# A change to a kernel

A Trainium2 kernel in raw Bass. Each change is traced through the code before it is run; then its result is given, and at the end why.

## The inputs

From the reference program:

~~~python
kernel_name = 'mk_conv_seq_d2_conv_nhwc128_r4_c4fa64'
~~~

The reference program's inputs, by name, type and shape:

~~~text
x: float32 [1, 64, 64, 32]
L0_conv_tm_ln_in_w: float32 [2, 32]
L0_conv_tm_ln_in_b: float32 [2, 32]
L0_conv_tm_ap_w: float32 [2, 32, 32]
L0_conv_tm_ap_b: float32 [2, 32]
L0_conv_tm_ag_w: float32 [2, 32, 32]
L0_conv_tm_ag_b: float32 [2, 32]
L0_conv_tm_bp_w: float32 [2, 32, 32]
L0_conv_tm_bp_b: float32 [2, 32]
L0_conv_tm_bg_w: float32 [2, 32, 32]
L0_conv_tm_bg_b: float32 [2, 32]
L0_conv_tm_g_w: float32 [2, 32, 32]
L0_conv_tm_g_b: float32 [2, 32]
L0_conv_tm_lnout_w: float32 [2, 32]
L0_conv_tm_lnout_b: float32 [2, 32]
L0_conv_tm_zo_w: float32 [2, 32, 32]
L0_conv_tm_zo_b: float32 [2, 32]
L0_conv_ta_ln_w: float32 [2, 32]
L0_conv_ta_ln_b: float32 [2, 32]
L0_conv_ta_q_w: float32 [2, 32, 128]
L0_conv_ta_k_w: float32 [2, 32, 128]
L0_conv_ta_v_w: float32 [2, 32, 128]
L0_conv_ta_b_w: float32 [2, 32, 4]
L0_conv_ta_g_w: float32 [2, 32, 128]
L0_conv_ta_g_b: float32 [2, 128]
L0_conv_ta_o_w: float32 [2, 128, 32]
L0_conv_ta_o_b: float32 [2, 32]
L0_conv_pt_ln_w: float32 [32]
L0_conv_pt_ln_b: float32 [32]
L0_conv_pt_1_w: float32 [32, 128]
L0_conv_pt_1_b: float32 [128]
L0_conv_pt_2_w: float32 [128, 32]
L0_conv_pt_2_b: float32 [32]
L1_conv_w1: float32 [32, 8]
L1_conv_b1: float32 [8]
L1_conv_gamma: float32 [8]
L1_conv_beta: float32 [8]
L1_conv_mean: float32 [8]
L1_conv_var: float32 [8]
L1_conv_w2: float32 [8, 200]
L1_conv_b2: float32 [200]
~~~

## The kernel

This version passes the check below. Parts that the changes do not touch are left out, as marked.

~~~python
from contextlib import ExitStack
import concourse.bass as bass
from concourse import mybir
ALU = mybir.AluOpType
ACT = mybir.ActivationFunctionType
F32 = mybir.dt.float32
F32R = mybir.dt.float32r
AX_X = mybir.AxisListType.X
N = 64
C = 32
GB = 128 // C
RB = N // GB
F = RB * N
HALF = F // 2
HB = RB // 2
H = 4
# ... lines 17 to 19 left out
PAD = KS // 2
# ... lines 21 to 35 left out
TAW = 2 * 128 + GB * H + C
CONST = ("center", "mean", "ident", "bdscale", "pair")
def build_program(nc, z_rows, z_cols, vecs, consts, selrow, tm_w, tm_rows, ta_w, ta_qk, pt_w, inv_w1, inv_w2, out):
    with ExitStack() as ctx:
        def sb(name, cols, dt=F32, parts=128):
            return ctx.enter_context(nc.sbuf_tensor(name, [parts, cols], dt))
# ... lines 42 to 49 stand in the diff
                if name == norm + "_xn":
                    return "ln_xn", 2 * [n for n in NORMS if n not in LN_BIAS_FOLDED].index(norm)
                if name.startswith(norm + "_"):
                    return "ln_" + name[len(norm) + 1:], 2 * NORMS.index(norm)
            for kind in ("tm", "ta"):
# ... lines 55 to 57 left out
        def sig(name):
            name = shared(name)[0]
            if name not in signals:
                signals[name] = ctx.enter_context(nc.semaphore(name))
            return signals[name]
        def at(name, count):
            return shared(name)[1] + count
        psum = ctx.enter_context(nc.psum_tensor("psum", [128, 8 * HALF], F32))
        bank = [psum[:, i * HALF:(i + 1) * HALF] for i in range(8)]
# ... lines 67 to 72 left out
        taw = sb("taw", 2 * TAW)
        ptw = sb("ptw", 4 * 128 + C)
        ivw1 = sb("ivw1", 128)
        def V(name):
            return vec[:, VEC[name]:VEC[name] + 1]
        def K(name):
            i = CONST.index(name)
            return cst[:, 128 * i:128 * i + 128]
        halfgb = sb("halfgb", 4)
        selr = sb("selr", 128, F32R, parts=2)
        rows = sb("rows", 2 * 512, F32R, parts=2)
# ... lines 84 to 103 stand in the diff
        soft = sb("soft", 8 * HALF)
        E_ = [soft[:, i * HALF:(i + 1) * HALF] for i in range(NE)]
        PN = [soft[:, i * HALF:(i + 1) * HALF] for i in (4, 5)]
        PT = [soft[:, i * HALF:(i + 1) * HALF] for i in (6, 7)]
        lnroom = sb("lnroom", 4 * F)
        sq, logv, rstd, xn = [[room[:, i * F:(i + 1) * F] for room in (lnroom, Y)] for i in range(4)]
        x = sb("x", F)
        y = sb("y", F)
        gate = sb("gate", F)
# ... lines 113 to 122 stand in the diff
        brow = y[0:16, :]
        avout = [y[:, i * 256:(i + 1) * 256] for i in range(2)]
        z1T = sb("z1T", F)
        z1R = sb("z1R", F)
        z2R = sb("z2R", F)
        z2T, z4T, z3T = z0R, z0T, z1R
# ... lines 129 to 146 left out
        def half(buf, ch):
            return buf[:, ch * HALF:(ch + 1) * HALF]
        def raw_cols(ap):
            return ap.rearrange("p (n r g) -> p n g r", n=HB, g=GB)
        def sorted_cols(ap):
            return ap.rearrange("p (n g r) -> p n g r", n=HB, g=GB)
        xpad_v = xpad[:, :].rearrange("p (a b) -> p a b", b=PW)
        def window(ch, dr, dn):
            r0 = PAD + HB * ch + dr
            return xpad_v[:, r0:r0 + HB, PAD + dn:PAD + dn + N]
# ... lines 157 to 176 stand in the diff
        SUMS += [(HEAD_SINGLES + 2 * i, HEAD_SINGLES + 2 * i + 1) for i in range(PAIRS)]
        SUMS += [(i,) for i in range(HEAD_SINGLES + 2 * PAIRS, TAPS)]
        def term_of(tap):
# ... lines 180 to 188 stand in the diff
            "tm0_lng": (z0T, xg, 1, (0, 1), (2, 3), "tm0_lnin", "eps5"),
            "tm0_lno": (tB, y, 0, (6, 7), (4, 5), "tm0_lnout", "eps5x16"),
            "tm1_ln": (upd, x, 0, (0, 1), (2, 3), "tm1_lnin", "eps5"),
# ... lines 192 to 200 left out
        def _(sp):
# ... lines 202 to 208 left out
            def relayout(i, name):
                sp.wait_ge(sig(f"{name}_permuted"), at(f"{name}_permuted", 1))
                sp.dma_start(hop[i][:, :], perm[i][:, :]).then_inc(sig(f"{name}_hop"), 16)
                sp.wait_ge(sig(f"{name}_hop"), at(f"{name}_hop", 16))
                for g in range(GB):
                    sp.dma_start(arrive[i][g * C:(g + 1) * C, :].rearrange("c (s f) -> c s f", s=GB),
                                 hop[i][:, g * RB * RB:(g + 1) * RB * RB].rearrange("(s c) f -> c s f", s=GB),
                                 ).then_inc(sig(f"{name}_arrived"), 16)
# ... lines 217 to 239 stand in the diff
            sp.dma_start(xpad_v[C:128, 0:PAD, :], xpad_v[0:128 - C, RB:RB + PAD, :]).then_inc(sig("halo"), 16)
            sp.dma_start(xpad_v[0:128 - C, PAD + RB:PH, :], xpad_v[C:128, PAD:2 * PAD, :]).then_inc(sig("halo"), 16)
            for ch in range(2):
                sp.wait_ge(sig("inv_result"), at("inv_result", ch + 1))
                sp.dma_start(out[:, ch * HALF:(ch + 1) * HALF], half(res, ch)).then_inc(sig("stored"), 16)
            sp.wait_ge(sig("stored"), at("stored", 32))
        @block.gpsimd
        def _(pool):
# ... lines 248 to 258 left out
            def settle(i, name, dst, is_gate=False):
                pool.wait_ge(sig(f"{name}_arrived"), at(f"{name}_arrived", 16 * GB))
                src = arrive[i][:, :].rearrange("p (s r n) -> p r s n", s=GB, n=RB)
# ... lines 262 to 264 left out
                else:
                    op = pool.tensor_copy(dst, src)
                op.then_inc(sig(f"{name}_settled"), 1)
            permute(0, "z1", z1T, "tm0_z")
            permute(1, "gate1", th, "tm1_gtanh")
# ... lines 270 to 296 stand in the diff
            attention("ta1")
            pool.wait_ge(sig("ta1_probs"), at("ta1_probs", TILES))
            pool.memset(xpad[:, :], 0.0).then_inc(sig("xpad_zero"), 1)
# ... lines 300 to 306 left out
        def _(act):
            def squares(name):
                src, dst, sset, cb, vb, w, eps = LN[name]
# ... lines 310 to 312 left out
            def log_variance(name, ch):
                src, dst, sset, cb, vb, w, eps = LN[name]
# ... lines 315 to 324 left out
            def layer_norm(name, then_tanh=True):
                nc.scalar.preload_act_table_set("natural_log_exp_and_others")
                squares(name)
                deviations(name)
                if then_tanh:
                    nc.scalar.preload_act_table_set("exp_and_others")
# ... lines 331 to 347 left out
            def gate_tanh(st, s):
                for ch in range(2):
                    act.wait_ge(sig(f"{st}_gproj"), at(f"{st}_gproj", ch + 1))
                    act.wait_ge(sig("halfgb"), at("halfgb", 1))
                    nc.scalar.activation(half(th, ch), bank[(2, 0)[s] + ch], ACT.Tanh, bias=halfgb[:, s:s + 1],
                                         scale=0.5).then_inc(sig(f"{st}_gtanh"), 1)
# ... lines 354 to 380 left out
            def attention(st, s):
                layer_norm(f"{st}_ln")
                for ch in range(2):
                    act.wait_ge(sig(f"{st}_bproj"), at(f"{st}_bproj", ch + 1))
                    nc.scalar.activation(brow[:, ch * HALF:(ch + 1) * HALF], bank[4 + ch][0:16, :],
                                         ACT.Copy).then_inc(sig(f"{st}_brow"), 1)
                for ch in range(2):
                    for h in (0, 2):
# ... lines 389 to 426 stand in the diff
            attention("ta1", 1)
            layer_norm("pt_ln", False)
            act.wait_ge(sig("folded"), 1)
            for n in range(0, 8, 2):
                act.wait_ge(sig("pt_hproj"), at("pt_hproj", n + 1))
                nc.scalar.activation(hid[n], bank[4 + n % 4], ACT.Relu, bias=folded[:, 2:3]).then_inc(sig("pt_hact"), 1)
            act.wait_ge(sig("bn_ready"), at("bn_ready", 1))
            for ch in range(2):
                act.wait_ge(sig("inv_zproj"), at("inv_zproj", ch + 1))
                nc.scalar.activation(half(zr, ch), bank[2 + ch][:, :], ACT.Relu, bias=bnscale[:, 3:4],
                                     scale=bnscale[:, 2:3]).then_inc(sig("inv_zr"), 1)
# ... lines 438 to 441 left out
        def _(dve):
            def layer_norm(name):
                src, dst, sset, cb, vb, w, eps = LN[name]
                if name in LN_BIAS_FOLDED:
                    for ch in range(2):
                        dve.wait_ge(sig(f"{name}_rstd"), at(f"{name}_rstd", ch + 1))
                        nc.vector.scalar_tensor_tensor(half(dst, ch), bank[cb[ch]], V(w + "_w"), half(rstd[sset], ch),
                                                       ALU.mult, ALU.mult).then_inc(sig(f"{name}_x"), 1)
                    return
                for ch in range(2):
                    dve.wait_ge(sig(f"{name}_rstd"), at(f"{name}_rstd", ch + 1))
                    nc.vector.tensor_tensor(half(xn[sset], ch), bank[cb[ch]][:, :], half(rstd[sset], ch),
                                            ALU.mult).then_inc(sig(f"{name}_xn"), 1)
                    dve.wait_ge(sig(f"{name}_xn"), at(f"{name}_xn", ch + 1))
                    nc.vector.tensor_scalar(half(dst, ch), half(xn[sset], ch), V(w + "_w"), V(w + "_b"),
                                            ALU.mult, ALU.add).then_inc(sig(f"{name}_x"), 1)
# ... lines 458 to 463 left out
            dve.wait_ge(sig("rows_hi"), at("rows_hi", 1))
            nc.vector.scalar_tensor_tensor(rows[:, :], rowhi.bitcast(F32), V("lo_row")[0:2, :], rowraw[:, :],
                                           ALU.mult, ALU.add).then_inc(sig("rows_ready"), 1)
# ... lines 467 to 472 stand in the diff
                                        bank[6 + s][:, :].rearrange("p (h m) -> p h m", h=H),
                                        K("bdscale").unsqueeze(1).broadcast_to([128, H, 128]), ALU.mult).then_inc(sig("wyh_ready"), 1)
            def involution_weights():
                dve.wait_ge(sig("in_ivw2"), at("in_ivw2", 16))
                nc.vector.tensor_copy(w2hi, ivw2raw).then_inc(sig("w2_hi"), 1)
            def other_weights():
                dve.wait_ge(sig("w2_hi"), at("w2_hi", 1))
                nc.vector.scalar_tensor_tensor(w2s[:, :], w2hi.bitcast(F32), V("lo_w"), ivw2raw,
                                               ALU.mult, ALU.add).then_inc(sig("w2_ready"), 1)
            def attention_weights():
                dve.wait_ge(sig("in_taw"), at("in_taw", 16))
# ... lines 484 to 496 stand in the diff
                dve.wait_ge(sig("bn_b"), at("bn_b", 2))
                nc.vector.scalar_tensor_tensor(bnscale[:, 3:4], bnscale[:, 0:1], bnscale[:, 2:3], V("bn_beta"),
                                               ALU.mult, ALU.add).then_inc(sig("bn_ready"), 1)
            def ab_product(st):
                for u in range(8):
                    dve.wait_ge(sig(f"{st}_abtanh"), at(f"{st}_abtanh", u + 1))
                    for i2 in range(2):
                        for ch in range(2):
                            src = slice(64 * i2, 64 * i2 + 64)
                            last = nc.vector.scalar_tensor_tensor(
# ... lines 507 to 511 left out
            def tm_rest(st, s, g, zres, znew, others, weights):
# ... lines 513 to 536 left out
                for ch in range(2):
                    dve.wait_ge(sig(f"{st}_zo"), at(f"{st}_zo", ch + 1))
                    nc.vector.scalar_tensor_tensor(half(upd, ch), bank[6 + ch][:, :], folded[:, s:s + 1], half(g, ch),
                                                   ALU.add, ALU.mult).then_inc(sig(f"{st}_upd"), 1)
                for ch in range(2):
                    dve.wait_ge(sig(f"{st}_upd"), at(f"{st}_upd", ch + 1))
                    nc.vector.tensor_tensor(half(znew, ch), half(upd, ch), half(zres, ch), ALU.add).then_inc(sig(f"{st}_z"), 1)
            ab_product("tm0")
            tm_rest("tm0", 0, gate, z0T, z1T, (), involution_weights)
# ... lines 546 to 567 stand in the diff
                        nc.vector.tensor_copy(half(Y[:, h * F:(h + 1) * F], ch), bank[YBANKS[ch][h]]).then_inc(sig(f"{st}_y_dve"), 1)
                dve.wait_ge(sig(f"{st}_braw"), at(f"{st}_braw", 32))
                nc.vector.tensor_copy(bhi[:, :], braw[:, :]).then_inc(sig(f"{st}_bhi"), 1)
                dve.wait_ge(sig(f"{st}_bhi"), at(f"{st}_bhi", 1))
                for again in range(2):
# ... lines 573 to 589 stand in the diff
                        nc.vector.tensor_reduce(rsum[:, 8 * u:8 * u + 8], E_[u % NE].rearrange("p (a k) -> p a k", k=N),
# ... lines 591 to 620 stand in the diff
                nc.vector.tensor_scalar(hid[n], bank[4 + n % 4], folded[:, 2:3], 0.0, ALU.add, ALU.max).then_inc(sig("pt_hdve"), 1)
            def padded_result(ch):
                dve.wait_ge(sig("xpad_zero"), at("xpad_zero", 1))
                dve.wait_ge(sig("pt_hused"), at("pt_hused", ch + 1))
                nc.vector.scalar_tensor_tensor(window(ch, 0, 0), rows8(bank[ch][:, :]), V("pt_b2"), rows8(half(z4T, ch)),
                                               ALU.add, ALU.add).then_inc(sig("pt_z"), 1)
# ... lines 627 to 655 left out
        def _(pe):
            mm = nc.tensor.matmul
            def keep_warm(b, n, operand=cst):
                for _ in range(n):
                    mm(bank[b][:, 0:256], operand[:, 0:128], operand[:, 0:256], start=True, stop=True, skip_group_check=True)
# ... lines 661 to 675 left out
            def layer_norm(name, waits, warm=None):
                centre(name, waits)
                variance(name)
                if warm is None:
                    warm = WARM_LN - 1 if name in LN_BIAS_FOLDED else WARM_LN
                keep_warm(2 if name.endswith("lno") else 4, warm)
# ... lines 682 to 719 left out
            def triangle_back(st, s, in_gap):
# ... lines 721 to 733 left out
                for n in range(RB):
                    if n == HB:
                        pe.wait_ge(sig("folded"), 1)
                    last = nc.tensor.transpose(bank[2 + n // HB][:, (n % HB) * N:(n % HB + 1) * N],
# ... lines 738 to 761 left out
            def attention(st, s, swap, ln_waits):
                w0 = s * TAW
                layer_norm(f"{st}_ln", ln_waits)
                pe.wait_ge(sig("in_taw"), at("in_taw", 16))
                for ch in range(2):
                    pe.wait_ge(sig(f"{st}_ln_x"), at(f"{st}_ln_x", ch + 1))
                    mm(bank[4 + ch][0:16, :], taw[:, w0 + 256:w0 + 272], half(x, ch), start=True, stop=True).then_inc(sig(f"{st}_bproj"), 1)
                for ch in range(2):
                    for h in range(H):
                        if ch == 1 and YBANKS[ch][h] >= 4:
# ... lines 772 to 874 stand in the diff
                    pe.wait_ge(sig("pt_ln_x"), at("pt_ln_x", n // 4 + 1))
                    if n >= 4:
                        pe.wait_ge(sig("pt_hdve" if n % 2 else "pt_hact"), (n - 4) // 2 + 1)
                    mm(bank[4 + n % 4], ptw[:, (n % 4) * 128:(n % 4 + 1) * 128], half(x, n // 4), start=True, stop=True,
                       ).then_inc(sig("pt_hproj"), 1)
            def second_layer(ch):
                pe.wait_ge(sig("pt_hact"), 2 * ch + 2)
                pe.wait_ge(sig("pt_hdve"), 2 * ch + 2)
                for g in range(GB):
                    last = mm(bank[ch][C * g:C * g + C, :], ptw[:, 512:512 + C], hid[4 * ch + g], start=True, stop=True,
                              skip_group_check=True)
# ... lines 886 to 898 left out
            LAG = 2
            kern = 0
            for j in range(len(SUMS) + LAG):
                while kern < TAPS and (j >= len(SUMS) or kern <= SUMS[j][-1]):
# ... lines 903 to 905 left out
                    for ch in range(2):
                        pe.wait_ge(sig("inv_zst"), ch + 1)
                        last = mm(half(kern_banks(kern), ch), w2s[:, p * 128:(p + 1) * 128], half(zst, ch), start=True, stop=True)
# ... lines 909 to 964 left out
    pair = (p[:, None] % N == p[None, :] % N).astype(f4)
# ... lines 966 to 1003 left out
        args.append(nc.dram_tensor(name, v.shape, F32, kind="ExternalInput").ap())
# ... lines 1005 to 1008 left out
~~~

## The check

Each version is built for the chip and then run in the instruction-level simulator with its race detector on. The run must end, and the outputs must be finite and agree with the reference within bounds. A version can fail by a data race, a semaphore race, a deadlock, NaN or inf, wrong values, a read of memory that it has not written, or a refusal by the build. The simulator fills memory that was never written with NaN and refuses most reads of bytes that still belong to an earlier tile.

## Change 1, to the kernel above

~~~diff
--- before.py
+++ after.py
@@ -42,8 +42,8 @@
         signals = {}
         NORMS = ("tm0_ln", "tm0_lng", "tm0_lno", "tm1_ln", "tm1_lno", "ta0_ln", "ta1_ln", "pt_ln")
         RAISES = {"abproj": 8, "abtanh": 8, "ab": 8, "t": 4, "tB_act": 1, "tB_dve": 1, "bhi": 1, "braw": 32, "bias_hop": 16,
-                  "yproj": 8, "y_act": 4, "y_dve": 4, "fill": 16, "fill_act": 16, "opened": 8, "xhi": 1, "xlo": 1, "xstacked": 16 * GB * 4}
-        RAISES.update({k: 16 for k in ("scores", "max", "shifted", "exp", "sum", "rinv", "probs", "ptrans", "PT", "av", "og")})
+                  "yproj": 8, "y_act": 4, "y_dve": 4, "vproj": 8, "v_act": 4, "v_dve": 4, "gates": 8, "g_act": 8, "opened": 8, "znew": 4}
+        RAISES.update({k: 16 for k in ("scores", "max", "lowered", "exp", "sum", "rinv", "probs", "ptrans", "PT", "av", "og")})
         RAISES["avout"] = 15
         def shared(name):
             for norm in NORMS:
@@ -84,20 +84,19 @@
         pairr = sb("pairr", 128, F32R)
         wyh = sb("wyh", 2 * H * 128)
         wohalf = sb("wohalf", 2 * C)
-        wvg = sb("wvg", 2 * 256, F32R)
+        identr = sb("identr", 128, F32R)
         bnscale = sb("bnscale", 4)
         folded = sb("folded", 3)
         w2s = sb("w2s", TAPS * 128, F32R)
-        xstack = sb("xstack", GB * F, F32R)
         Y = sb("Y", H * F)
-        xbd = sb("xbd", RB * 128)
+        ab = sb("ab", RB * 128)
         vals = sb("vals", 8 * HALF)
         gth = sb("gth", GB * F)
         og = sb("og", GB * F)
         braw = sb("braw", H * N)
         bhi = sb("bhi", H * N, F32R)
         bst = sb("bst", 2 * H * N, F32R)
-        mx = sb("mx", 16 * 8)
+        mx = sb("mx", 16 * 8, F32R)
         rsum = sb("rsum", 16 * 8)
         rinv = sb("rinv", 16 * 8)
         NE = 4
@@ -113,10 +112,7 @@
         gateR = sb("gateR", F)
         th = sb("th", F)
         xg = gateR
-        xhi, xlo = th[:, :].bitcast(F32R), gateR[:, :].bitcast(F32R)
-        wvghi = xstack[:, 0:512]
         abth = soft[:, 4 * HALF:5 * HALF]
-        ab = xbd
         tP = og[0:64, 0:2 * F]
         tB = og[:, 2 * F:3 * F]
         upd = og[:, 3 * F:4 * F]
@@ -157,20 +153,23 @@
         def rows8(ap):
             return ap.rearrange("p (a b) -> p a b", b=N)
         TILES = 16
-        LAG_P, LAG_A = 3, 4
+        LAG_T, LAG_A, LAG_G, LAG_OUT = 3, 4, 5, 6
+        QUADS = 4
         def tile_of(t):
-            return t // 8, 2 * (t % 8)
+            return t // GB, t % GB
         YBANKS = ((2, 3, 6, 7), (0, 1, 4, 5))
-        FILL_STEPS = ((), (), (), ("v0", "g0"), ("v1", "g2"), ("v2",), ("v3", "g1"), ("v4", "g3"), ("v5",),
-                      ("v6", "g4"), ("v7", "g6"), ("g5",), ("g7",))
-        OUT_PARTS = {True: ((0, 2, 0, RB, 8), (2, GB, 0, HB, 12), (2, GB, HB, RB, TILES)),
-                     False: ((0, 2, 0, HB, 4), (0, 2, HB, RB, 8), (2, GB, 0, HB, 12), (2, GB, HB, RB, TILES))}
-        OUT_STEPS = {True: (16, 18, None), False: (16, 17, 18, None)}
-        FILL = [k for step in FILL_STEPS for k in step]
-        def filled(kind):
-            return FILL.index(kind) + 1
-        def opened(kind):
-            return [k for k in FILL if k[0] == "g"].index(kind) + 1
+        VBANKS = ((2, 3, 6, 7), (0, 1, 4, 5))
+        GBANKS = ((2, 3, 6, 7), (4, 5, 6, 7))
+        T_BANK, OUT_BANK, AV_BANK = 4, 5, 6
+        def value_block(m, g, i2):
+            return ((m // 2) * GB + g) * HALF + ((m % 2) * 2 + i2) * 128
+        def av_pairs():
+            return psum[:, AV_BANK * HALF:(AV_BANK + 2) * HALF].rearrange("p (a f) -> p a f", a=2)[:, :, 0:128].rearrange(
+                "p a (i q) -> p a i q", i=2)
+        def rows_of(buf, m):
+            return buf[:, 4 * m * N:4 * (m + 1) * N]
+        def cols_of(buf, m):
+            return buf.rearrange("p (n r) -> p n r", r=RB)[:, :, 4 * m:4 * m + 4]
         TAP_ORDER = sorted(range(TAPS), key=lambda p: (p % KS != PAD, p))
         HEAD_SINGLES, PAIRS = 1, 12
         SUMS = [(i,) for i in range(HEAD_SINGLES)]
@@ -180,9 +179,7 @@
             return [tap in taps for taps in SUMS].index(True)
         def kern_banks(i):
             return psum[:, (2 + 2 * (i % 3)) * HALF:(4 + 2 * (i % 3)) * HALF]
-        WARM_START, WARM_LN, WARM_HOP, WARM_HEAD = 3, 5, 4, 1
-        WARM_TAIL, WARM_END = (0, 0, 0, 0), 2
-        WARM_STEP = [1 if t in (3, 4) else 0 for t in range(TILES + LAG_P)]
+        WARM_START, WARM_LN = 3, 5
         WARM_TRIANGLE, WARM_KERNEL = 2, 4
         LN = {
             "tm0_ln": (z0R, x, 0, (0, 1), (2, 3), "tm0_lnin", "eps5"),
@@ -217,23 +214,13 @@
             relayout(0, "z1")
             relayout(1, "gate1")
             relayout(2, "z2")
-            def stack(st, parts, blocks=range(GB)):
-                for part in parts:
-                    src, ready = (xhi, "xhi") if part < 2 else (xlo, "xlo")
-                    sp.wait_ge(sig(f"{st}_{ready}"), at(f"{st}_{ready}", 1))
-                    for g in blocks:
-                        sp.dma_start(xstack[part * C:(part + 1) * C, g * F:(g + 1) * F].bitcast(F32),
-                                     src[g * C:(g + 1) * C, :].bitcast(F32)).then_inc(sig(f"{st}_xstacked"), 16)
             def attention(st, s):
-                stack(st, (0,), (0, 1))
                 sp.wait_ge(sig(f"{st}_brow"), at(f"{st}_brow", 2))
                 sp.dma_start(bias_hop[s][:, :], brow).then_inc(sig(f"{st}_bias_hop"), 16)
-                stack(st, (0,), (2, 3))
                 sp.wait_ge(sig(f"{st}_bias_hop"), at(f"{st}_bias_hop", 16))
                 for part in range(2):
                     sp.dma_start(braw[part * N:(part + 1) * N, :].rearrange("q (h k) -> q h k", h=H),
                                  bias_hop[s].rearrange("(h g) (r k) -> (g r) h k", h=H, k=N)).then_inc(sig(f"{st}_braw"), 16)
-                stack(st, (1, 2, 3))
             attention("ta0", 0)
             attention("ta1", 1)
             sp.wait_ge(sig("pt_z"), at("pt_z", 2))
@@ -270,27 +257,33 @@
             settle(0, "z1", z1R)
             settle(1, "gate1", gateR, is_gate=True)
             def attention(st):
-                for t in range(TILES + LAG_A):
-                    if t < TILES:
-                        pool.wait_ge(sig(f"{st}_rinv"), at(f"{st}_rinv", t + 1))
-                        if t >= 2:
-                            pool.wait_ge(sig(f"{st}_ptrans"), at(f"{st}_ptrans", t - 1))
+                def opened(ch):
+                    for g in range(GB):
+                        pool.wait_ge(sig(f"{st}_g_act"), at(f"{st}_g_act", GB * ch + g + 1))
+                        part = gth[:, g * F + ch * HALF:g * F + (ch + 1) * HALF]
+                        pool.tensor_scalar(part, part, 1.0, 1.0, ALU.mult, ALU.add).then_inc(sig(f"{st}_opened"), 1)
+                opened(0)
+                for t in range(1, TILES + LAG_G):
+                    if t <= TILES:
+                        u = t - 1
+                        pool.wait_ge(sig(f"{st}_rinv"), at(f"{st}_rinv", u + 1))
+                        if u >= 2:
+                            pool.wait_ge(sig(f"{st}_ptrans"), at(f"{st}_ptrans", u - 1))
                         pool.tensor_tensor(
-                            PN[t % 2][:, :].rearrange("p (a k) -> p a k", k=N),
-                            E_[t % NE][:, :].rearrange("p (a k) -> p a k", k=N),
-                            rinv[:, 8 * t:8 * t + 8].unsqueeze(2).broadcast_to([128, 8, N]), ALU.mult,
+                            PN[u % 2][:, :].rearrange("p (a k) -> p a k", k=N),
+                            E_[u % NE][:, :].rearrange("p (a k) -> p a k", k=N),
+                            rinv[:, 8 * u:8 * u + 8].unsqueeze(2).broadcast_to([128, 8, N]), ALU.mult,
                         ).then_inc(sig(f"{st}_probs"), 1)
-                    if LAG_A <= t < TILES + LAG_A - 1:
-                        u = t - LAG_A
-                        gp, r = tile_of(u)
-                        pos = slice(r * N, (r + 2) * N)
-                        pair = slice(2 * gp, 2 * gp + 2)
-                        pool.wait_ge(sig(f"{st}_opened"), at(f"{st}_opened", opened(f"g{2 * (2 * gp + 1) + r // HB}")))
-                        pool.wait_ge(sig(f"{st}_avout"), at(f"{st}_avout", u + 1))
-                        pool.tensor_tensor(
-                            og[:, :].rearrange("p (g f) -> p g f", g=GB)[:, pair, pos],
-                            gth[:, :].rearrange("p (g f) -> p g f", g=GB)[:, pair, pos],
-                            avout[u % 2][:, :].rearrange("p (g f) -> p g f", g=2), ALU.mult).then_inc(sig(f"{st}_og"), 1)
+                    if t == 4:
+                        opened(1)
+                    if t >= LAG_G:
+                        u = t - LAG_G
+                        m, g = tile_of(u)
+                        pos = slice(g * F + 4 * m * N, g * F + 4 * (m + 1) * N)
+                        if u < TILES - 1:
+                            pool.wait_ge(sig(f"{st}_opened"), at(f"{st}_opened", GB * (m // 2) + g + 1))
+                            pool.wait_ge(sig(f"{st}_avout"), at(f"{st}_avout", u + 1))
+                            pool.tensor_tensor(og[:, pos], gth[:, pos], avout[u % 2], ALU.mult).then_inc(sig(f"{st}_og"), 1)
             permute(2, "z2", z2R, "tm1_z")
             settle(2, "z2", z2T)
             attention("ta0")
@@ -389,38 +382,40 @@
                         act.wait_ge(sig(f"{st}_yproj"), at(f"{st}_yproj", 4 * ch + h + 1))
                         nc.scalar.activation(half(Y[:, h * F:(h + 1) * F], ch), bank[YBANKS[ch][h]],
                                              ACT.Copy).then_inc(sig(f"{st}_y_act"), 1)
-                def fill(kind):
-                    n = int(kind[1])
-                    act.wait_ge(sig(f"{st}_fill"), at(f"{st}_fill", filled(kind)))
-                    src = bank[6 + FILL.index(kind) % 2]
-                    if kind[0] == "g":
-                        op = nc.scalar.activation(gth[:, n * HALF:(n + 1) * HALF], src, ACT.Tanh,
-                                                  bias=halfgb[:, 2 + s:3 + s], scale=0.5)
-                    else:
-                        op = nc.scalar.activation(vals[:, n * HALF:(n + 1) * HALF], src, ACT.Copy)
-                    op.then_inc(sig(f"{st}_fill_act"), 1)
+                for ch in range(2):
+                    for g in (0, 2):
+                        act.wait_ge(sig(f"{st}_vproj"), at(f"{st}_vproj", 4 * ch + g + 1))
+                        nc.scalar.activation(vals[:, (4 * ch + g) * HALF:(4 * ch + g + 1) * HALF], bank[VBANKS[ch][g]],
+                                             ACT.Copy).then_inc(sig(f"{st}_v_act"), 1)
+                def gate(ch, g):
+                    act.wait_ge(sig(f"{st}_gates"), at(f"{st}_gates", GB * ch + g + 1))
+                    nc.scalar.activation(gth[:, g * F + ch * HALF:g * F + (ch + 1) * HALF], bank[GBANKS[ch][g]], ACT.Tanh,
+                                         bias=halfgb[:, 2 + s:3 + s], scale=0.5).then_inc(sig(f"{st}_g_act"), 1)
+                def exponentials(t):
+                    act.wait_ge(sig(f"{st}_lowered"), at(f"{st}_lowered", t + 1))
+                    if t >= NE:
+                        act.wait_ge(sig(f"{st}_probs"), at(f"{st}_probs", t - NE + 1))
+                    nc.scalar.activation(E_[t % NE], bank[t % 4], ACT.Exp).then_inc(sig(f"{st}_exp"), 1)
+                def transposed_out(u):
+                    act.wait_ge(sig(f"{st}_ptrans"), at(f"{st}_ptrans", u + 1))
+                    if u >= 2:
+                        act.wait_ge(sig(f"{st}_av"), at(f"{st}_av", u - 1))
+                    nc.scalar.activation(PT[u % 2], bank[T_BANK], ACT.Copy).then_inc(sig(f"{st}_PT"), 1)
                 def values_out(u):
                     act.wait_ge(sig(f"{st}_av"), at(f"{st}_av", u + 1))
                     if u >= 2:
                         act.wait_ge(sig(f"{st}_og"), at(f"{st}_og", u - 1))
                     nc.scalar.activation(
-                        avout[u % 2][:, :].rearrange("p (g a q) -> p a g q", g=2, a=2),
-                        psum[:, 4 * HALF:6 * HALF].rearrange("p (a f) -> p a f", a=2)[:, :, 0:128].rearrange("p a (g q) -> p a g q", g=2),
-                        ACT.Copy).then_inc(sig(f"{st}_avout"), 1)
-                def transposed_out(u):
-                    act.wait_ge(sig(f"{st}_ptrans"), at(f"{st}_ptrans", u + 1))
-                    if u >= 2:
-                        act.wait_ge(sig(f"{st}_av"), at(f"{st}_av", u - 1))
-                    nc.scalar.activation(PT[u % 2], bank[2 + u % 2], ACT.Copy).then_inc(sig(f"{st}_PT"), 1)
+                        avout[u % 2][:, :].rearrange("p (i a q) -> p a i q", i=2, a=2), av_pairs(), ACT.Copy).then_inc(sig(f"{st}_avout"), 1)
+                for g in range(GB):
+                    gate(0, g)
                 for t in range(TILES + LAG_A):
-                    if t < len(FILL_STEPS):
-                        for kind in FILL_STEPS[t]:
-                            fill(kind)
-                    if LAG_P <= t < TILES + LAG_P:
-                        transposed_out(t - LAG_P)
+                    if LAG_T <= t < TILES + LAG_T:
+                        transposed_out(t - LAG_T)
                     if t < TILES:
-                        act.wait_ge(sig(f"{st}_shifted"), at(f"{st}_shifted", t + 1))
-                        nc.scalar.activation(E_[t % NE], E_[t % NE], ACT.Exp).then_inc(sig(f"{st}_exp"), 1)
+                        exponentials(t)
+                    if t < GB:
+                        gate(1, t)
                     if LAG_A <= t < TILES + LAG_A - 1:
                         values_out(t - LAG_A)
             attention("ta0", 0)
@@ -467,6 +462,7 @@
             layer_norm("tm0_ln")
             dve.wait_ge(sig("in_const"), at("in_const", 16))
             nc.vector.tensor_copy(pairr[:, :], K("pair")).then_inc(sig("pair_ready"), 1)
+            nc.vector.tensor_copy(identr[:, :], K("ident")).then_inc(sig("pair_ready"), 1)
             for s in range(2):
                 dve.wait_ge(sig("qk_product"), at("qk_product", s + 1))
                 nc.vector.tensor_tensor(wyh[:, s * 512:(s + 1) * 512].rearrange("p (h m) -> p h m", h=H),
@@ -484,13 +480,6 @@
                 for s in range(2):
                     nc.vector.tensor_scalar(wohalf[:, s * C:(s + 1) * C], taw[:, s * TAW + 272:s * TAW + 304], 0.5, None,
                                             ALU.mult).then_inc(sig("wo_ready"), 1)
-                nc.vector.tensor_copy(wvghi.rearrange("p (s m) -> p s m", s=2),
-                                      taw[:, :].rearrange("p (s m) -> p s m", s=2)[:, :, 0:256]).then_inc(sig("wvg_hi"), 1)
-                dve.wait_ge(sig("wvg_hi"), at("wvg_hi", 1))
-                nc.vector.scalar_tensor_tensor(wvg[:, :].rearrange("p (s m) -> p s m", s=2),
-                                               wvghi.bitcast(F32).rearrange("p (s m) -> p s m", s=2), V("lo_q"),
-                                               taw[:, :].rearrange("p (s m) -> p s m", s=2)[:, :, 0:256],
-                                               ALU.mult, ALU.add).then_inc(sig("wvg_ready"), 1)
                 dve.wait_ge(sig("bn_a"), at("bn_a", 1))
                 nc.vector.tensor_tensor(bnscale[:, 2:3], bnscale[:, 1:2], V("bn_gamma"), ALU.mult).then_inc(sig("bn_b"), 1)
                 nc.vector.tensor_tensor(bnscale[:, 0:1], V("bn_b1"), V("bn_mean"), ALU.subtract).then_inc(sig("bn_b"), 1)
@@ -546,22 +535,17 @@
             layer_norm("tm1_ln")
             ab_product("tm1")
             tm_rest("tm1", 1, gateR, z1R, z2R, ("z1_settled", "gate1_settled"), other_weights)
-            def attention(st, s, zres, znew, others, z_steps):
+            def attention(st, s, zres, znew, others, part_of):
                 layer_norm(f"{st}_ln")
-                def residual(ch):
-                    for name in others:
+                def residual(m):
+                    for name in others if m == 0 else ():
                         dve.wait_ge(sig(name), at(name, 1))
-                    dve.wait_ge(sig(f"{st}_oproj"), at(f"{st}_oproj", ch + 1))
-                    nc.vector.scalar_tensor_tensor(half(znew, ch), bank[6 + ch], V(f"{st}_ob"), half(zres, ch),
-                                                   ALU.add, ALU.add).then_inc(sig(f"{st}_z"), 1)
-                dve.wait_ge(sig(f"{st}_ln_x"), at(f"{st}_ln_x", 2))
-                nc.vector.tensor_copy(xhi, x[:, :]).then_inc(sig(f"{st}_xhi"), 1)
-                dve.wait_ge(sig(f"{st}_xhi"), at(f"{st}_xhi", 1))
-                nc.vector.tensor_tensor(xlo, x[:, :], xhi.bitcast(F32), ALU.subtract).then_inc(sig(f"{st}_xlo"), 1)
-                xb = xbd[:, :].rearrange("p (r a q) -> p r a q", a=2, q=N)
-                for g2 in range(2):
-                    nc.vector.tensor_scalar(xb[:, :, g2, :], rows8(x[:, :]), V(f"mask_g{g2}"), None,
-                                            ALU.mult).then_inc(sig(f"{st}_xbd"), 1)
+                    dve.wait_ge(sig(f"{st}_oproj"), at(f"{st}_oproj", m + 1))
+                    src = bank[OUT_BANK][:, 0:256]
+                    if part_of is cols_of:
+                        src = src.rearrange("p (n r) -> p n r", r=4)
+                    nc.vector.scalar_tensor_tensor(part_of(znew, m), src, V(f"{st}_ob"), part_of(zres, m),
+                                                   ALU.add, ALU.add).then_inc(sig(f"{st}_znew"), 1)
                 for ch in range(2):
                     for h in (1, 3):
                         dve.wait_ge(sig(f"{st}_yproj"), at(f"{st}_yproj", 4 * ch + h + 1))
@@ -573,17 +557,19 @@
                     nc.vector.scalar_tensor_tensor(bst[:, :].rearrange("p (h a k) -> p h a k", h=H, a=2)[:, :, again, :],
                                                    bhi[:, :].bitcast(F32).rearrange("p (h k) -> p h k", h=H), V("lo_pair"),
                                                    braw[:, :].rearrange("p (h k) -> p h k", h=H), ALU.mult, ALU.add).then_inc(sig(f"{st}_bst"), 1)
-                for t in range(TILES + LAG_A):
-                    if t < TILES:
-                        sc = bank[t % 2].rearrange("p (a k) -> p a k", k=N)
-                        dve.wait_ge(sig(f"{st}_scores"), at(f"{st}_scores", t + 1))
-                        nc.vector.tensor_reduce(mx[:, 8 * t:8 * t + 8], sc, AX_X, ALU.max).then_inc(sig(f"{st}_max"), 1)
-                        dve.wait_ge(sig(f"{st}_max"), at(f"{st}_max", t + 1))
-                        if t >= NE:
-                            dve.wait_ge(sig(f"{st}_probs"), at(f"{st}_probs", t - NE + 1))
-                        nc.vector.tensor_tensor(E_[t % NE].rearrange("p (a k) -> p a k", k=N), sc,
-                                                mx[:, 8 * t:8 * t + 8].unsqueeze(2).broadcast_to([128, 8, N]),
-                                                ALU.subtract).then_inc(sig(f"{st}_shifted"), 1)
+                for ch in range(2):
+                    for g in (1, 3):
+                        dve.wait_ge(sig(f"{st}_vproj"), at(f"{st}_vproj", 4 * ch + g + 1))
+                        nc.vector.tensor_copy(vals[:, (4 * ch + g) * HALF:(4 * ch + g + 1) * HALF],
+                                              bank[VBANKS[ch][g]]).then_inc(sig(f"{st}_v_dve"), 1)
+                def maximum(t):
+                    dve.wait_ge(sig(f"{st}_scores"), at(f"{st}_scores", t + 1))
+                    nc.vector.tensor_reduce(mx[:, 8 * t:8 * t + 8], bank[t % 4].rearrange("p (a k) -> p a k", k=N), AX_X, ALU.max,
+                                            negate=True).then_inc(sig(f"{st}_max"), 1)
+                maximum(0)
+                for t in range(TILES + LAG_OUT):
+                    if t + 1 < TILES:
+                        maximum(t + 1)
                     if 1 <= t <= TILES:
                         u = t - 1
                         dve.wait_ge(sig(f"{st}_exp"), at(f"{st}_exp", u + 1))
@@ -591,30 +577,20 @@
                                                 AX_X, ALU.add).then_inc(sig(f"{st}_sum"), 1)
                         dve.wait_ge(sig(f"{st}_sum"), at(f"{st}_sum", u + 1))
                         nc.vector.reciprocal(rinv[:, 8 * u:8 * u + 8], rsum[:, 8 * u:8 * u + 8]).then_inc(sig(f"{st}_rinv"), 1)
-                    for kind in FILL_STEPS[t - 1] if 1 <= t <= len(FILL_STEPS) else ():
-                        if kind[0] == "g":
-                            n = int(kind[1])
-                            dve.wait_ge(sig(f"{st}_fill_act"), at(f"{st}_fill_act", filled(kind)))
-                            nc.vector.tensor_scalar(gth[:, n * HALF:(n + 1) * HALF], gth[:, n * HALF:(n + 1) * HALF], 1.0, None,
-                                                    ALU.add).then_inc(sig(f"{st}_opened"), 1)
                     if t == TILES + LAG_A - 1:
                         u = TILES - 1
-                        gp, r = tile_of(u)
-                        pair = slice(2 * gp, 2 * gp + 2)
+                        m, g = tile_of(u)
+                        pos = slice(g * F + 4 * m * N, g * F + 4 * (m + 1) * N)
+                        dve.wait_ge(sig(f"{st}_opened"), at(f"{st}_opened", 8))
                         dve.wait_ge(sig(f"{st}_av"), at(f"{st}_av", TILES))
-                        for i2 in range(2):
-                            pos = slice((r + i2) * N, (r + i2 + 1) * N)
-                            last = nc.vector.tensor_tensor(
-                                og[:, :].rearrange("p (g f) -> p g f", g=GB)[:, pair, pos],
-                                gth[:, :].rearrange("p (g f) -> p g f", g=GB)[:, pair, pos],
-                                bank[4 + i2][:, 0:128].rearrange("p (g f) -> p g f", g=2), ALU.mult)
-                        last.then_inc(sig(f"{st}_og"), 1)
-                    for ch in range(2):
-                        if t == z_steps[ch]:
-                            residual(ch)
+                        nc.vector.tensor_tensor(
+                            og[:, pos].rearrange("p (i a q) -> p a i q", i=2, a=2),
+                            gth[:, pos].rearrange("p (i a q) -> p a i q", i=2, a=2), av_pairs(), ALU.mult).then_inc(sig(f"{st}_og"), 1)
+                    if t >= LAG_OUT and (t - LAG_OUT) % GB == GB - 1:
+                        residual((t - LAG_OUT) // GB)
             attention_weights()
-            attention("ta0", 0, z2T, z3T, ("z2_settled",), (TILES + LAG_A - 1, TILES + LAG_A - 1))
-            attention("ta1", 1, z3T, z4T, (), (TILES + LAG_A - 2, TILES + LAG_A - 1))
+            attention("ta0", 0, z2T, z3T, ("z2_settled",), cols_of)
+            attention("ta1", 1, z3T, z4T, (), rows_of)
             layer_norm("pt_ln")
             def relu(n):
                 dve.wait_ge(sig("pt_hproj"), at("pt_hproj", n + 1))
@@ -772,103 +748,107 @@
                             pe.wait_ge(sig(f"{st}_brow"), at(f"{st}_brow", YBANKS[ch][h] - 3))
                         mm(bank[YBANKS[ch][h]], wyh[:, s * 512 + h * 128:s * 512 + (h + 1) * 128], half(x, ch),
                            start=True, stop=True).then_inc(sig(f"{st}_yproj"), 1)
-                def fill(kind):
-                    m, n = FILL.index(kind), int(kind[1])
-                    if m >= 2:
-                        pe.wait_ge(sig(f"{st}_fill_act"), at(f"{st}_fill_act", m - 1))
-                    b = bank[6 + m % 2]
-                    pe.wait_ge(sig("wvg_ready"), at("wvg_ready", 1))
-                    pe.wait_ge(sig(f"{st}_xstacked"), at(f"{st}_xstacked", 16 * GB * 4))
-                    if kind[0] == "v":
+                def values(ch):
+                    pe.wait_ge(sig(f"{st}_y_act"), at(f"{st}_y_act", 2 * ch + 2))
+                    pe.wait_ge(sig(f"{st}_y_dve"), at(f"{st}_y_dve", 2 * ch + 2))
+                    for j in range(4):
                         for g in range(GB):
-                            x0 = g * F + 2 * n * N
-                            last = mm(b[:, 128 * g:128 * g + 128], xstack[:, x0:x0 + 128], wvg[:, s * 256:s * 256 + 128],
-                                      start=True, stop=True)
+                            r = 8 * ch + 2 * j
+                            last = mm(bank[VBANKS[ch][g]][:, 128 * j:128 * j + 128], x[C * g:C * g + C, r * N:(r + 2) * N], taw[C * g:C * g + C, w0:w0 + 128],
+                                      start=True, stop=True, skip_group_check=True)
+                            if j == 3:
+                                last.then_inc(sig(f"{st}_vproj"), 1)
+                def gates(ch):
+                    for g in range(GB):
+                        mm(bank[GBANKS[ch][g]], taw[C * g:C * g + C, w0 + 128:w0 + 256], x[C * g:C * g + C, ch * HALF:(ch + 1) * HALF],
+                           start=True, stop=True, skip_group_check=True).then_inc(sig(f"{st}_gates"), 1)
+                def scores(p):
+                    for t in (2 * p, 2 * p + 1):
+                        mm(bank[t % 4], pairr[:, :], bst[:, :], start=True, stop=False, skip_group_check=True)
+                    for a in range(2):
+                        for i2 in range(2):
+                            for t in (2 * p, 2 * p + 1):
+                                m, g = tile_of(t)
+                                r = 4 * m + 2 * i2 + a
+                                last = mm(bank[t % 4][64 * i2:64 * i2 + 64, :].rearrange("p (h a k) -> p h a k", h=H, a=2)[:, :, a, :],
+                                          x[C * g:C * g + C, r * N:(r + 1) * N],
+                                          Y[C * g:C * g + C, :].rearrange("p (h f) -> p h f", h=H)[:, :, r * N:(r + 1) * N],
+                                          start=False, stop=False, skip_group_check=True)
+                                if a == 1 and i2 == 1:
+                                    last.then_inc(sig(f"{st}_scores"), 1)
+                values(0)
+                values(1)
+                pe.wait_ge(sig(f"{st}_v_act"), at(f"{st}_v_act", 2))
+                pe.wait_ge(sig(f"{st}_v_dve"), at(f"{st}_v_dve", 2))
+                gates(0)
+                pe.wait_ge(sig(f"{st}_bst"), at(f"{st}_bst", 2))
+                pe.wait_ge(sig("pair_ready"), at("pair_ready", 2))
+                pe.wait_ge(sig(f"{st}_v_act"), at(f"{st}_v_act", 3))
+                pe.wait_ge(sig(f"{st}_v_dve"), at(f"{st}_v_dve", 3))
+                scores(0)
+                pe.wait_ge(sig(f"{st}_g_act"), at(f"{st}_g_act", 2))
+                scores(1)
+                pe.wait_ge(sig(f"{st}_v_act"), at(f"{st}_v_act", 4))
+                pe.wait_ge(sig(f"{st}_v_dve"), at(f"{st}_v_dve", 4))
+                pe.wait_ge(sig(f"{st}_g_act"), at(f"{st}_g_act", 4))
+                gates(1)
+                def out_projection(m):
+                    pe.wait_ge(sig("wo_ready"), at("wo_ready", 2))
+                    pe.wait_ge(sig(f"{st}_og"), at(f"{st}_og", 4 * m + 4))
+                    if m == 0:
+                        pe.wait_ge(sig(f"{st}_g_act"), at(f"{st}_g_act", 6))
                     else:
-                        last = mm(b, wvg[:, s * 256 + 128:s * 256 + 256], xstack[:, n * HALF:(n + 1) * HALF], start=True, stop=True)
-                    last.then_inc(sig(f"{st}_fill"), 1)
-                pe.wait_ge(sig(f"{st}_y_act"), at(f"{st}_y_act", 4))
-                pe.wait_ge(sig(f"{st}_y_dve"), at(f"{st}_y_dve", 4))
-                pe.wait_ge(sig(f"{st}_xbd"), at(f"{st}_xbd", 2))
-                keep_warm(7, WARM_HOP)
-                pe.wait_ge(sig(f"{st}_bst"), at(f"{st}_bst", 2))
-                pe.wait_ge(sig("pair_ready"), at("pair_ready", 1))
-                pe.wait_ge(sig(f"{st}_brow"), at(f"{st}_brow", 2))
-                def out_projection(t):
-                    if t not in OUT_STEPS[swap]:
-                        return
-                    g0, g1, r0, r1, tiles = OUT_PARTS[swap][OUT_STEPS[swap].index(t)]
-                    gs, rs = slice(g0, g1), slice(r0, r1)
-                    pe.wait_ge(sig("wo_ready"), at("wo_ready", 2))
-                    pe.wait_ge(sig(f"{st}_og"), at(f"{st}_og", tiles))
-                    pe.wait_ge(sig(f"{st}_fill_act"), at(f"{st}_fill_act", len(FILL)))
-                    for ch in range(2):
-                        for b in range(GB):
-                            o = bank[6 + ch][C * b:C * b + C, :]
-                            if swap:
-                                q = og[:, :].rearrange("p (g r q) -> p q g r", g=GB, r=RB)[:, b * RB + ch * HB:b * RB + (ch + 1) * HB, gs, rs]
-                                o = o.rearrange("p (q g r) -> p q g r", g=GB, r=RB)[:, :, gs, rs]
-                            elif gs.start <= b < gs.stop and rs.start <= ch * HB < rs.stop:
-                                q = og[:, b * F + ch * HALF:b * F + (ch + 1) * HALF]
-                            else:
-                                continue
-                            last = mm(o, wohalf[:, s * C:(s + 1) * C], q, start=True, stop=True, skip_group_check=True)
-                        if g1 == GB and (t is None if swap else r0 == ch * HB):
-                            last.then_inc(sig(f"{st}_oproj"), 1)
-                for t in range(TILES + LAG_A):
+                        pe.wait_ge(sig(f"{st}_znew"), at(f"{st}_znew", m))
+                    for b in range(GB):
+                        if swap:
+                            q = og[:, :].rearrange("p (g r q) -> p q g r", g=GB, r=RB)[:, b * RB:(b + 1) * RB, :, 4 * m:4 * m + 4]
+                        else:
+                            q = rows_of(og[:, b * F:(b + 1) * F], m)
+                        last = mm(bank[OUT_BANK][C * b:C * b + C, 0:256], wohalf[:, s * C:(s + 1) * C], q,
+                                  start=True, stop=True, skip_group_check=True)
+                    last.then_inc(sig(f"{st}_oproj"), 1)
+                for t in range(TILES + LAG_OUT):
+                    if LAG_T <= t < TILES + LAG_T:
+                        u = t - LAG_T
+                        if u == 0:
+                            pe.wait_ge(sig(f"{st}_g_act"), at(f"{st}_g_act", 5))
+                        else:
+                            pe.wait_ge(sig(f"{st}_PT"), at(f"{st}_PT", u))
+                        pe.wait_ge(sig(f"{st}_probs"), at(f"{st}_probs", u + 1))
+                        for h in range(H):
+                            last = nc.tensor.transpose(bank[T_BANK][:, 128 * h:128 * h + 128],
+                                                       PN[u % 2][:, 128 * h:128 * h + 128], K("ident"))
+                        last.then_inc(sig(f"{st}_ptrans"), 1)
                     if t < TILES:
-                        gp, r0 = tile_of(t)
-                        if t >= 2:
-                            pe.wait_ge(sig(f"{st}_shifted"), at(f"{st}_shifted", t - 1))
-                        b = bank[t % 2]
-                        mm(b, pairr[:, :], bst[:, :], start=True, stop=False, skip_group_check=True)
-                        for i2 in range(2):
-                            r = r0 + i2
-                            last = mm(b.rearrange("p (h a k) -> p h a k", h=H, a=2)[:, :, i2, :],
-                                      xbd[64 * gp:64 * gp + 64, r * 128:(r + 1) * 128],
-                                      Y[64 * gp:64 * gp + 64, :].rearrange("p (h f) -> p h f", h=H)[:, :, r * N:(r + 1) * N],
-                                      start=False, stop=True, skip_group_check=True)
-                        last.then_inc(sig(f"{st}_scores"), 1)
-                    if t < LAG_P:
-                        keep_warm(4, WARM_HEAD)
-                    if t < len(FILL_STEPS):
-                        for kind in FILL_STEPS[t]:
-                            fill(kind)
-                    if LAG_P <= t < TILES + LAG_P:
-                        u = t - LAG_P
-                        if u >= 2:
-                            pe.wait_ge(sig(f"{st}_PT"), at(f"{st}_PT", u - 1))
-                        keep_warm(2 + u % 2, WARM_STEP[t])
-                        pe.wait_ge(sig(f"{st}_probs"), at(f"{st}_probs", u + 1))
-                        for k in range(4):
-                            last = nc.tensor.transpose(bank[2 + u % 2][:, 128 * k:128 * k + 128],
-                                                       PN[u % 2][:, 128 * k:128 * k + 128], K("ident"))
-                        last.then_inc(sig(f"{st}_ptrans"), 1)
-                    if t >= LAG_A:
+                        pe.wait_ge(sig(f"{st}_max"), at(f"{st}_max", t + 1))
+                        mm(bank[t % 4].rearrange("p (a k) -> p a k", k=N), identr[:, :],
+                           mx[:, 8 * t:8 * t + 8].unsqueeze(2).broadcast_to([128, 8, N]),
+                           start=False, stop=True, skip_group_check=True).then_inc(sig(f"{st}_lowered"), 1)
+                    if LAG_A <= t < TILES + LAG_A:
                         u = t - LAG_A
-                        gp, r0 = tile_of(u)
-                        if t >= TILES:
-                            pe.wait_ge(sig(f"{st}_shifted"), at(f"{st}_shifted", TILES))
-                            keep_warm(0, WARM_TAIL[t - TILES])
+                        m, g = tile_of(u)
                         pe.wait_ge(sig(f"{st}_PT"), at(f"{st}_PT", u + 1))
-                        pe.wait_ge(sig(f"{st}_fill_act"), at(f"{st}_fill_act", filled(f"v{u % 8}")))
-                        if u >= 1:
+                        if u == 0:
+                            pe.wait_ge(sig(f"{st}_g_act"), at(f"{st}_g_act", 8))
+                        else:
                             pe.wait_ge(sig(f"{st}_avout"), at(f"{st}_avout", u))
                         for i2 in range(2):
-                            for g2 in range(2):
+                            v0 = value_block(m, g, i2)
+                            for a in range(2):
                                 for h in range(H):
-                                    v0 = ((u % 8) * GB + 2 * gp + g2) * 128 + h * C
-                                    p0 = h * 128 + g2 * 64
-                                    o0 = g2 * 64
-                                    last = mm(bank[4 + i2][C * h:C * h + C, o0:o0 + 64], vals[64 * i2:64 * i2 + 64, v0:v0 + C],
-                                              PT[u % 2][64 * i2:64 * i2 + 64, p0:p0 + 64], start=True, stop=True, skip_group_check=True)
+                                    last = mm(bank[AV_BANK + a][C * h:C * h + C, 64 * i2:64 * i2 + 64],
+                                              vals[64 * a:64 * a + 64, v0 + C * h:v0 + C * h + C],
+                                              PT[u % 2][64 * a:64 * a + 64, 128 * h + 64 * i2:128 * h + 64 * i2 + 64],
+                                              start=True, stop=True, skip_group_check=True)
                         last.then_inc(sig(f"{st}_av"), 1)
-                    out_projection(t)
-                keep_warm(0, WARM_END)
-                out_projection(None)
+                    if t >= 2 and t % 2 == 0 and t + 3 < TILES:
+                        pe.wait_ge(sig(f"{st}_exp"), at(f"{st}_exp", t))
+                        scores(t // 2 + 1)
+                    if t >= LAG_OUT and (t - LAG_OUT) % GB == GB - 1:
+                        out_projection((t - LAG_OUT) // GB)
             attention("ta0", 0, True, ([("tm1_upd", 1)], [("tm1_upd", 2)]))
-            attention("ta1", 1, False, ([("ta0_z", 1)], [("ta0_z", 2)]))
-            layer_norm("pt_ln", ([("ta1_z", 1)], [("ta1_z", 2)]))
+            attention("ta1", 1, False, ([("ta0_znew", 4)], []))
+            layer_norm("pt_ln", ([("ta1_znew", 2)], [("ta1_znew", 4)]))
             pe.wait_ge(sig("in_ptw"), at("in_ptw", 16))
             def hidden(ns):
                 for n in ns:
~~~

### Trace

1. Hunks in order.
- RAISES: drops fill and stack names, adds vproj 8, v_act/v_dve 4, gates 8, g_act 8, lowered 16, znew 4.
- Buffers: wvg and xstack go, identr comes, xbd becomes ab, mx becomes F32R; the xhi/xlo/wvghi aliases go.
- Constants: tiles become (m, g) = (t // 4, t % 4); VBANKS, GBANKS, T_BANK 4, OUT_BANK 5, AV_BANK 6.
- SP: stacking DMAs go.
- Pool: opened(0/1), probs lagging 1, og lagging 5.
- ACT: value copies, gate, exp straight from PSUM, PT and avout copies.
- DVE: identr copy, no wvg; negated maximum, four residual quarters.
- PE: values, gates, scores in pairs, identity matmul adding -max, four out projections.

2. Space. xstack was 4096 x 4 = 16 KiB and wvg 2 KiB per partition; identr adds 512 B. Use falls.

3. PSUM ahead of the loop. values(0) writes banks 2,3,6,7 after y_act 2 and y_dve 2, which are the ch 0 Y banks. values(1) writes 0,1,4,5 after counts 4; the bias projection in 4,5 was read first, since the Y projection into those banks waits on brow. gates(0) reuses 2,3,6,7 after v_act 2 and v_dve 2. scores(0) writes banks 0,1 after v_act 3 (bank 0) and v_dve 3 (bank 1). scores(1) writes 2,3 after g_act 2. gates(1) writes 4..7 after v counts 4 and g_act 4. Each reuse has its reader counted.

4. Do different row tiles write one bank at once? The Trainium skill's PSUM page calls that a collision that software must avoid. In values, group g writes only VBANKS[ch][g]; in gates, only GBANKS[ch][g]. In scores, g = t % 4 and the bank is t % 4, so the 32-row tile is fixed per bank; the full-array bias and identity matmuls overlap its rows. In AV, row half a goes to bank 6 + a. Within each of these steps, no pair of disjoint row tiles shares a bank.

5. Accumulation. `pairr` opens with start=True over the whole bank. The four x/Y matmuls write [64*i2, (h,a,k)] with start=False, and identr adds last. The DVE maximum reads in mid-group, after `scores` t+1; the PSUM page allows a synchronised read of a partial sum. lowered(t) waits max t+1, so PE does not write while DVE reads.

6. Score bank reuse: scores(t // 2 + 1) at even t fills tiles t+2 and t+3 over t-2 and t-1, after exp count t, meaning tile t-1 is done. Trips t = 2, 4, ..., 12 give p = 2..7, which ends at tile 15.

7. The other banks. Transpose 0 (bank 4) waits g_act 5; gate(1,0), bank 4, is the fifth. Later ones wait PT u. AV 0 waits g_act 8, later ones avout u. out_projection(0) waits g_act 6, where gate(1,1) frees bank 5; later ones wait znew m. Bank 5 therefore has one writer and one reader in turn.

8. Deadlock, early trips. PE t=0: lowered(0) needs max 1, from scores(0). PE t=2: scores(2) needs exp 2; ACT t=1 reaches that after gate(1,0), whose gates(1) was issued before the loop. PE t=3: probs 1 needs Pool past opened(0), g_act 4, already available. ACT gate(1,3) at t=3 follows exp(3), which has no probs wait. Pool's opened(1) at t=4 needs just that. No cycle.

9. Middle trip, t=9. DVE residual(0) waits oproj 1. PE t=9 needs og 4: Pool t=8, after probs tile 7, rinv 8 (DVE t=8) and avout 4 (ACT t=7). PE t=9 also needs max 10, made at DVE t=8. DVE's own max(10) at t=9 needs scores 11, issued at PE t=8. Apart from `oproj` 1, which PE t=9 raises itself, everything named here comes from earlier trips.

10. Last trips. Pool does og 0..14, DVE tile 15 at t=19, total 16. Can the DVE increment satisfy PE's wait for 12? DVE waits av 16; PE's AV 15 waits avout 15; ACT's values_out(14) waits og 13. So 12 is already passed. The wait for 16 needs both engines. Residuals run at t = 9, 13, 17, 21, within the loop of 22.

11. Indices. The value block is ((m//2)*4+g)*512 + ((m%2)*2+i2)*128, that is row 4m+2*i2 with a on the partition half. Scores use r = 4m+2*i2+a, partition (i2,q), column (h,a,k). Transposing head h gives partition (a,k), column (i2,q), which AV reads. avout order (i,a,q) is row 4m+2i+a, matching pos. The swapped output column order (q,g,r) equals cols_of with n = q*4+g.

12. SBUF reuse. exp(t) into E_[t%4] waits probs t-3, which follows the sum's read through rinv. PN waits ptrans u-1, PT waits av u-1, avout waits og u-1. Is brow (in y) still being read by the hop DMA when avout writes? PE waited bst 2, which follows braw and the hop, before any AV.

13. Values. taw must repeat per quadrant; the removed stack multiplied hi and lo parts of x against it by quadrant, which needs that repeat. mx rounded to F32R shifts every key in a row alike, so softmax is unaffected. Is the F32R reduce output refused? It is a maximum, not a sum, so nothing accumulates; the Trainium skill does not say how the builder treats it. The zero-step moving operand is likewise unsettled.

14. Next norms. ta1_ln waits znew 4 before centring; pt_ln waits 2, then 4, matching column halves 0..511 and 512..1023. pair_ready gains a second DVE increment and PE waits 2. Whether a left-out line uses a dropped name cannot be seen.

15. Weighing. No printed line yields a race, cycle or wrong index. The riskiest new access is the identity matmul into a bank that DVE has just read, closed by `pe.wait_ge(sig(f"{st}_max"), at(f"{st}_max", t + 1))`. The residual doubt is a builder check on mx. The forecast is a pass.

Verdict before the run: it passes the check (chance of passing: 77 in 100).

### Result

The version failed with a data race.

~~~text
PsumBankConflict: PSUM bank conflict (core 0): DVE READ(psum) and the earlier PE WRITE(psum) both use PSUM bank 5, partitions 0-31, and nothing orders them: the earlier instruction is PE instruction #929 and engine DVE is only synchronized with PE instructions through #906.
Prior Instruction I-2668 :  PE Matmult wait:S[ta_g_act]>=14 out=[dt.float32@psum_set+2560:[[4096, 32], [1, 256]]] in=[dt.float32@og_set:[[4096, 128], [1, 256]], dt.float32@wohalf_set+32:[[64, 128], [1, 32]]] start_tensor_calc=True stop_tensor_calc=True tile_size=(128, 32) tile_position=(0, 0) 
Current Instruction I-1312 : DVE TensorScalarPtr wait:S[ta_oproj]>=3 out=[dt.float32@z0T_set:[[1024, 128], [1, 256]]] in=[dt.float32@psum_set+2560:[[4096, 128], [1, 256]], dt.float32@vec_set+13:[[64, 128], [1, 1]], dt.float32@z1R_set:[[1024, 128], [1, 256]]] op0=AluOpType.add reverse0=False op1=AluOpType.add reverse1=False apply_transpose=False is_tensor_scalar_addr=False is_scalar_tensor_tensor=True is_tensor_tensor_scan=False negate_second_output=False  update:S[ta_znew]++1
~~~

## Trying a fix

DVE's residual reads bank 5 on `S[ta_oproj]>=3`, while PE instruction #929, the first output-projection matmul of `ta1` (its `ta_g_act` wait of 14 is 8 + 6), writes it; DVE is synchronized with PE only through #906. The two attentions share one semaphore, and `at` adds the first stage's increments. `RAISES` has no `oproj`, so the offset is 2: `residual(0)` asks for 2 + 1 = 3. `out_projection` now increments once per quarter, so `ta0` leaves 4 and the wait passes before `ta1` has projected anything. The RAISES hunk, which adds `znew` but not `oproj`, set it off. The repair must supply 4 there; all `ta1` residuals then wait for 5 to 8. The other printed attention counts agree with their increments.

~~~diff
--- before.py
+++ after.py
@@ -43,5 +43,5 @@
         NORMS = ("tm0_ln", "tm0_lng", "tm0_lno", "tm1_ln", "tm1_lno", "ta0_ln", "ta1_ln", "pt_ln")
         RAISES = {"abproj": 8, "abtanh": 8, "ab": 8, "t": 4, "tB_act": 1, "tB_dve": 1, "bhi": 1, "braw": 32, "bias_hop": 16,
-                  "yproj": 8, "y_act": 4, "y_dve": 4, "vproj": 8, "v_act": 4, "v_dve": 4, "gates": 8, "g_act": 8, "opened": 8, "znew": 4}
+                  "yproj": 8, "y_act": 4, "y_dve": 4, "vproj": 8, "v_act": 4, "v_dve": 4, "gates": 8, "g_act": 8, "opened": 8, "oproj": 4, "znew": 4}
         RAISES.update({k: 16 for k in ("scores", "max", "lowered", "exp", "sum", "rinv", "probs", "ptrans", "PT", "av", "og")})
         RAISES["avout"] = 15
~~~

With offset 4, each `ta1` residual waits for its own quarter's projection, and PE's `znew` waits then protect bank 5 from the next write. The `ta0` waits keep their values. The table also serves `tm`, whose printed output signal is `zo`; a left-out `tm` use of `oproj` is unlikely. The remaining risk is a second fault in the tail of `ta1` or in the final norm, which the early residual hid. A pass is likely. Chance of passing: 86 in 100.

The patched version passed the check.

The pass confirms that the count of 4 closes the conflict on bank 5, and no second fault shows; the patched version was not run on a chip. The patch cures the fault with one table entry and gives up nothing of the change: the `ta0` waits stay as they were. The default of 2 stands in a left-out line, but the message's wait for 3 at the first residual of `ta1`, which asks for a count of 1, gives it. The forecast guessed at left-out `tm` lines. No other printed count needs mending.

## Why change 1 failed

The rule comes from `return shared(name)[1] + count`: for a wait of the second stage to count that stage's own increments as written, the offset must equal what the earlier stage raises. Before the change each attention raised `oproj` twice, which the unlisted default matched, as it still does for `brow`, `bproj` and `bst`. A chip would be exposed too: the Trainium skill's PSUM page says a TensorE write meeting a VectorE read in one bank and quadrant raises `PSUM_COLLISION` and can return wrong data; an early read without overlap takes old contents.

The trace in hindsight. Step 1 listed the `RAISES` edits, yet no later step compared that table with the increments of `oproj` per stage. Step 9, "DVE residual(0) waits oproj 1", holds only for `ta0`; the trace took `ta1` to behave alike. Step 7's "Bank 5 therefore has one writer and one reader in turn" is false in `ta1` for the same reason, and so is step 15's claim that no printed line yields a race. Step 14 counted the doubled `pair_ready` but not the doubled `oproj`.

The code before the run showed it: the added `"znew": 4` beside a missing `oproj`, the old `at(f"{st}_oproj", ch + 1)` for two halves, and the new `at(f"{st}_oproj", m + 1)` with `m` up to 3. The unlisted default itself is not printed, but the old passing use of `oproj` points to two. Step 13's doubts about `mx` and the zero-step operand are answered as far as the check goes: the patched version keeps both and passes.

To carry over. When stages share a semaphore through a table of raises per stage, recount every name whose number of increments changes, unlisted names included, and compute the wait values of the second stage, not only the first.
